# A change to a kernel

A Trainium2 kernel in raw Bass for eight cores. Each change is traced through the code before it is run; then its result is given, and at the end why.

## The inputs

From the reference program:

~~~python
kernel_name = 'mk_recurrent_d1_jaxref_1024_f14e6c'
~~~

The reference program's inputs, by name, type and shape, before any split over the cores:

~~~text
L0_attn_x: float32 [4, 4096, 1024]
L0_attn_Wq: float32 [1024, 1024]
L0_attn_bq: float32 [1024]
L0_attn_Wk: float32 [1024, 1024]
L0_attn_bk: float32 [1024]
L0_attn_Wv: float32 [1024, 1024]
L0_attn_bv: float32 [1024]
L0_attn_Wo: float32 [1024, 1024]
L0_attn_norm_w: float32 [64]
L0_ffn_gate_w: float32 [8, 1024]
L0_ffn_gate_b: float32 [8]
L0_ffn_expert_w: float32 [8, 1024, 1024]
L0_ffn_expert_b: float32 [8, 1024]
~~~

## The kernel

This version passes the check below. Parts that the changes do not touch are left out, as marked.

~~~python
import numpy as np
import ml_dtypes
import concourse.bass as bass
import concourse.mybir as mybir
from concourse.bass_utils import run_bass_kernel_spmd
from contextlib import ExitStack
F32 = mybir.dt.float32
BF16 = mybir.dt.bfloat16
U32 = mybir.dt.uint32
AF = mybir.ActivationFunctionType
ALU = mybir.AluOpType
AX = mybir.AxisListType
# ... lines 13 to 18 left out
def make_cfg(S=4096, D=1024, NH=16, NE=8):
# ... lines 20 to 29 left out
def build_program(cfg):
    nc = bass.Bass("TRN2", target_bir_lowering=False)
    S, D, KI, C2, RC = cfg["S"], cfg["D"], cfg["KI"], cfg["C2"], cfg["RC"]
    SO, RCO, NE, NQG = cfg["SO"], cfg["RCO"], cfg["NE"], cfg["NQG"]
    NG = S // 512
    NGO = SO // 512
    NTILE = (2 * SO + 127 * NE) // 128
# ... lines 37 to 44 left out
    gb_d = dt("gb", [128, NE], F32, kind="ExternalInput")
# ... lines 46 to 48 left out
    bv_d = dt("bv_bc", [128, D], F32, kind="ExternalInput")
# ... lines 50 to 53 left out
    mk_d = dt("masks_h", [2, 128, 128], BF16, kind="ExternalInput")
    rm_d = dt("rmat", [2, 128, 128], BF16, kind="ExternalInput")
    rt_d = dt("rtab", [128, 128], F32, kind="ExternalInput")
    ti_d = dt("tokid", [128, 4 * RCO], U32, kind="ExternalInput")
    s0_d = dt("slots0", [NTILE * 128, 2], U32, kind="ExternalInput")
    qsp_d = dt("qsp", [C2, 128, SO], BF16)
    ksp_d = dt("ksp", [C2, 128, S], BF16)
    vsp_d = dt("vsp", [C2, 128, S], BF16)
# ... lines 62 to 64 left out
    slot_d = dt("slots", [NTILE * 128, 2], U32)
    y_d = [dt(f"ysum{i}", [SO + 128, 512], F32) for i in range(2)]
    out_d = dt("out", [SO, D], F32, kind="ExternalOutput")
    tiles = []
    for g in range(NG):
        tiles += [(g, "K", q) for q in range(4)]
        if g < NGO:
            tiles += [(g, "Q", q) for q in range(4)]
        tiles += [(g, "V", r) for r in range(4)]
    NT = len(tiles)
    n_kq = np.cumsum([t[1] != "V" for t in tiles])
    n_q = np.cumsum([t[1] == "Q" for t in tiles])
    n_v = np.cumsum([t[1] == "V" for t in tiles])
    NKQ = int(n_kq[-1])
    last_q = max(n for n in range(NT) if tiles[n][1] == "Q")
    last_k = max(n for n in range(NT) if tiles[n][1] == "K")
# ... lines 81 to 83 left out
        for qg in range(NQG):
# ... lines 85 to 156 left out
    sem = lambda name: es.enter_context(nc.semaphore(name))
    with es:
# ... lines 159 to 162 left out
        sb2 = sbt("sb2", 33824, BF16)
        ident = sbt("ident", 128, BF16)
        ones4 = sbt("ones4", 4, BF16)
        masks = sbt("masks", 2 * 128, BF16)
        rmat = sbt("rmat", 2 * 128, BF16)
        rtab = sbt("rtab", 128, F32)
        tokid = sbt("tokid", 4 * RCO, U32)
        st_rs = sbt("st_rs", RC, F32)
        st_nb = sbt("st_nb", RC, F32)
        bqT = sbt("bqT", C2, F32)
        bkT = sbt("bkT", C2, F32)
        gb_bc = sbt("gb_bc", NE, F32)
        nw4 = sbt("nw4", 4, F32)
        bst = sbt("bst", 2 * 2 * 6, F32)
        mv = sbt("mv", 2 * 4 * 2, F32)
        lnv = sbt("lnv", 4, F32)
        vk = sbt("vk", 64, F32)
        rk2 = [sbt(f"rk2_{i}", 64, F32) for i in range(2)]
        gw_sb = sbt("gw_sb", KI * NE, BF16)
# ... lines 182 to 188 left out
        cst = sbt("cst", 4, F32)
        mkp = sbt("mkp", 2 * RCO * NE - NE, BF16)
        def f32(t, a, n):
            return t[:, a:a + 2 * n].bitcast(F32)
        wk, wv, wq = we[0:2], we[2:4], we[4:6]
        xnT = [we[6][:, :], we[7][:, :]]
        xbuf = [f32(we[8 + i // 2], 2048 * (i % 2), 1024) for i in range(8)]
        rope = [f32(we[12 + i], 0, 2048) for i in range(2)]
        tb = [f32(we[14 + i], 0, 2048) for i in range(2)]
# ... lines 198 to 205 stand in the diff
        RE = RCO * NE
        L, W, O1, O2, PRE, POS = (
            f32(sb2, 23552 + 2 * RE * i, RE) for i in range(6))
        XE = f32(sb2, 25088, NTILE * NE)
        TE = f32(sb2, 25712, NE * 16)
        TB = f32(sb2, 25968, NE * NE)
        MK = mkp[:, RE - NE:2 * RE - NE]
        M1, M2, R1, R2, DD, EX, DN, P1, P2 = (
            f32(sb2, 26224 + 2 * RCO * i, RCO) for i in range(9))
        CNT, TL, TS, TEND = (f32(sb2, 26512 + 16 * i, NE) for i in range(4))
# ... lines 216 to 222 stand in the diff
        xs = [sb2[:, 27680 + 1024 * i:28704 + 1024 * i] for i in range(2)]
        xsT = [sb2[:, 29728 + 1024 * i:30752 + 1024 * i] for i in range(2)]
        yst = [f32(sb2, 31776 + 1024 * i, 512) for i in range(2)]
        zero = f32(sb2, 27680, 1024)
        woT = sb2[:, 0:8192]
        xnr = [f32(sb2, 18432 + 2048 * i, 1024) for i in range(2)]
# ... lines 229 to 233 left out
        def pst(name, cols, dtp):
            return es.enter_context(nc.psum_tensor(name, [128, cols], dtp))
        p01, p23, p45 = (pst(n, 1024, F32) for n in ("p01", "p23", "p45"))
        p6 = pst("p6", 512, F32)
        pbt = pst("pbt", 1024, BF16)
        ptri = [p01, p23, p45]
        pz = p6
        pmo = pbt[:, :].bitcast(F32)
        s_id, s_const, s_bv, s_small, s_set, s_mk, s_rc = (
            sem(n) for n in ("ident", "const", "ld_bv", "small", "cst_set",
                             "ld_masks", "ld_routing"))
        s_wk = [sem(f"ld_wk{i}") for i in range(4)]
        s_wq = [sem(f"ld_wq{i}") for i in range(4)]
        s_wv = [sem(f"ld_wv{i}") for i in range(2)]
# ... lines 248 to 256 stand in the diff
        s_pj, s_sq, s_var, s_rot, s_add = (
            sem(n) for n in ("proj", "sq", "var", "rot", "added"))
        s_vk, s_rk = sem("vk"), sem("rk2")
        s_lq, s_rq = sem("rq_log"), sem("rq2")
        s_vb, s_vm = sem("v_biased"), sem("v_scaled")
        s_kst = [sem(f"kq_stored{i}") for i in range(4)]
        s_vout = [sem(f"v_stored{i}") for i in range(3)]
        s_rqo = [sem(f"rq_stored{i}") for i in range(2)]
        s_lg, s_le, s_rt, s_ge, s_rm = (
            sem(n) for n in ("logits", "logits_out", "routed", "gate_exp",
                             "prefix"))
        s_zf, s_sca, s_sid = sem("slots_set"), sem("slots"), sem("ld_slots")
# ... lines 269 to 274 stand in the diff
            sem(n) for n in ("scores", "act_sq", "dve_cp", "dve_sq",
                             "pool_sq", "masked", "av"))
        s_zc = sem("z_copied")
        s_zout = [sem(f"z_stored{i}") for i in range(2)]
        s_xg = [sem(f"ld_xs{i}") for i in range(2)]
        s_mt, s_mh, s_me = sem("xs_turned"), sem("half_tile"), sem("chunk_out")
        s_yo = [sem(f"y_stored{i}") for i in range(2)]
        s_yg = [sem(f"ld_y{i}") for i in range(4)]
        s_xc = [sem(f"ld_xc{i}") for i in range(4)]
        s_zr = sem("ld_z")
        s_eb, s_o = sem("bias_mm"), sem("o_mm")
        s_t2, s_sil, s_xr, s_s, s_pr = (
            sem(n) for n in ("gated_y", "silu", "xn_row", "s_row",
                             "gated"))
        s_fin = [sem(f"final{i}") for i in range(2)]
        s_out = [sem(f"out{i}") for i in range(4)]
# ... lines 291 to 296 left out
        def load_x(E, rc):
            if rc >= 8:
                E.wait_ge(s_xn, rc - 7)
# ... lines 300 to 302 left out
        def load_rope(E, g):
            if g >= 2:
                E.wait_ge(s_rot, 4 * int(n_kq[last_tile(g - 2)]))
            E.dma_start(
                out=rope[g % 2].rearrange("p (j r) -> p j r", j=4),
                in_=rope_d[:, :, g * 512:(g + 1) * 512].rearrange(
                    "j p r -> p j r")).then_inc(s_rope[g % 2], 16)
        def store_xn(E, rc):
# ... lines 311 to 316 stand in the diff
                E.wait_ge(s_av, first_step[(w - 1, 0)])
            E.dma_start(out=kTw[sl], in_=ksp_d[w, :, :]
                        ).then_inc(s_kv[sl], 16)
            E.dma_start(out=v_w[sl], in_=vsp_d[w, :, :]
                        ).then_inc(s_kv[sl], 16)
        def wait_projections(E):
            E.wait_ge(s_var, NKQ)
            E.wait_ge(s_gt, 2)
            E.wait_ge(s_rt, RT_END)
            for i in range(4):
                E.wait_ge(s_kst[i], 16 * (NKQ // 4))
                E.wait_ge(s_xno[i], 16 * RCO // 4)
            for i in range(3):
                E.wait_ge(s_vout[i], 16 * ((RC // 2 + 2 - i) // 3))
            for i in range(2):
                E.wait_ge(s_rqo[i], 16 * (2 * NGO))
        def load_q(E, n):
            w, qg = divmod(n, NQG)
            if n >= 4:
                E.wait_ge(s_sc, first_step[divmod(n - 3, NQG)])
            E.dma_start(out=qT[n % 4],
                        in_=qsp_d[w, :, qg * 512:(qg + 1) * 512]
                        ).then_inc(s_qT[n % 4], 16)
        def load_rqb(E, n):
            w, qg = divmod(n, NQG)
            if n >= 2:
                E.wait_ge(s_zc, n - 1)
            for u in range(2):
                E.dma_start(
                    out=rqb[n % 2][64 * u:64 * u + 64, :],
                    in_=rq2_d[2 * w + u:2 * w + u + 1,
                              qg * 512:(qg + 1) * 512]
                    .broadcast_to([64, 512])).then_inc(s_rqb[n % 2], 16)
        def store_z(E, n):
            w, qg = divmod(n, NQG)
            E.wait_ge(s_zc, n + 1)
            E.dma_start(out=zsp_d[w, :, qg * 512:(qg + 1) * 512],
# ... lines 354 to 369 left out
        def sync_program(E):
# ... lines 371 to 373 left out
                load_x(E, rc)
            E.dma_start(out=ones4[:, :], in_=o4_d[:, :]).then_inc(s_const, 16)
            E.dma_start(out=bqT[:, :], in_=bqT_d[:, :]).then_inc(s_const, 16)
# ... lines 377 to 402 stand in the diff
                    load_x(E, 4 * g + 8 + q)
                if kind != "V":
                    m = int(n_kq[n]) - 1
                    E.wait_ge(s_add, 2 * m + 2)
                    to = ksp_d if kind == "K" else qsp_d
# ... lines 408 to 411 left out
                    ).then_inc(s_kst[m % 4], 16)
                if kind == "Q":
# ... lines 414 to 418 left out
                if kind == "V":
                    rc = 4 * g + q
                    if q % 2 == 1:
                        j = rc // 2
                        E.wait_ge(s_vm, 2 * rc + 2)
                        E.dma_start(
                            out=vsp_d[:, :, j * 256:(j + 1) * 256].rearrange(
# ... lines 426 to 435 stand in the diff
                            out=sidx[:, :].rearrange("p (k o) -> p k o", o=2),
# ... lines 437 to 445 stand in the diff
                if b - 1 in start_of and start_of[b - 1] >= 1:
                    n = start_of[b - 1]
                    if n + 3 < NQ:
                        load_q(E, n + 3)
                if b - 3 in start_of and 1 <= start_of[b - 3] < NQ - 1:
                    load_rqb(E, start_of[b - 3] + 1)
# ... lines 452 to 465 left out
            for rc in range(RCO):
                E.wait_ge(s_fin[rc % 2], rc // 2 + 1)
                E.dma_start(out=out_d[rc * 128:(rc + 1) * 128, :],
                            in_=yo[rc % 4]).then_inc(s_out[rc % 4], 16)
                if rc + 4 < RCO:
# ... lines 471 to 482 stand in the diff
        def pe_slot_free(E, n):
            if n >= 3:
                if tiles[n - 3][1] == "V":
# ... lines 486 to 488 left out
                    E.wait_ge(s_rot, 4 * int(n_kq[n - 3]))
        def pe_kq(E, n):
# ... lines 491 to 497 stand in the diff
                for ki in range(KI):
                    mm = E.matmul(
                        ptri[n % 3][:, eo * 512:(eo + 1) * 512],
                        w[c // 4][:, c % 4 * D + ki * 128:
                                  c % 4 * D + ki * 128 + 128],
                        xnT[g % 2][:, ki * 512:(ki + 1) * 512],
                        start=(ki == 0), stop=(ki == KI - 1))
                mm.then_inc(s_pj, 1)
        def pe_var(E, n):
            g, kind, q = tiles[n]
            m = int(n_kq[n]) - 1
            if m == 0:
# ... lines 510 to 515 stand in the diff
                    if g == NGO + 1:
                        E.wait_ge(s_rt, RT_PRE)
                for b in range(4):
                    for eo in range(2):
                        mm = E.matmul(
                            p6[:, b * 16 + 4 * q:b * 16 + 4 * q + 4],
# ... lines 522 to 524 left out
            else:
# ... lines 526 to 530 left out
                for eo in range(2):
                    mm = E.matmul(p6[0:4, :], ones4[:, :],
                                  sqb[m % 3][:, eo * 512:(eo + 1) * 512],
                                  start=(eo == 0), stop=(eo == 1))
            mm.then_inc(s_var, 1)
        def pe_v(E, n):
# ... lines 537 to 540 left out
            for half in range(2):
                for ki in range(KI):
                    mm = E.matmul(
                        ptri[n % 3][:, half * 512:(half + 1) * 512],
                        xnT[g % 2][:, ki * 512 + r * 128:
                                   ki * 512 + r * 128 + 128],
                        wv[half][:, ki * 512:(ki + 1) * 512],
                        start=(ki == 0), stop=(ki == KI - 1))
                mm.then_inc(s_pj, 1)
        def pe_logits(E, g, r):
# ... lines 551 to 554 left out
            for ki in range(KI):
                mm = E.matmul(
                    p6[:, r * NE:(r + 1) * NE],
                    xnT[g % 2][:, ki * 512 + r * 128:
                               ki * 512 + r * 128 + 128],
                    gw_sb[:, ki * NE:(ki + 1) * NE],
                    start=(ki == 0), stop=(ki == KI - 1))
            if r == 3:
                mm.then_inc(s_lg, 1)
        def pe_prefix(E):
            E.wait_ge(s_vk, NGO + 1)
            E.wait_ge(s_rc, 48)
            E.wait_ge(s_rt, RT_MK)
            RE = RCO * NE
            E.matmul(p6[:, 128:128 + RE], rmat[:, 0:128], MK,
                     start=True, stop=False)
            for d in range(1, RCO):
                E.matmul(p6[:, 128:128 + RE], rmat[:, 128:256],
                         mkp[:, RE - NE - NE * d:2 * RE - NE - NE * d],
                         start=False, stop=(d == RCO - 1))
            for rc in range(RCO):
                mm = E.matmul(p6[:, 256:256 + NE], rmat[:, 128:256],
                              MK[:, rc * NE:(rc + 1) * NE],
                              start=(rc == 0), stop=(rc == RCO - 1))
# ... lines 579 to 585 stand in the diff
            for j in range(8):
                rc = 8 * h + j
                mm = E.transpose(pbt[0:NE, j * 128:(j + 1) * 128],
                                 gd[:, rc * NE:(rc + 1) * NE], ident[:, :])
            mm.then_inc(s_gT, 1)
        def pe_scores(E, i):
            w, qg, kn, kb, off, mask, who = steps[i]
# ... lines 593 to 600 stand in the diff
                else:
                    E.wait_ge(s_cpy, int(n_cpy[i - 3]))
            for u in range(2):
                mm = E.matmul(
                    ptri[i % 3][:, u * 512 + off:(u + 1) * 512],
                    kTw[w % 2][64 * u:64 * u + 64, kb * 128:(kb + 1) * 128],
                    qT[n % 4][64 * u:64 * u + 64, off:512],
                    start=True, stop=True, tile_position=(64 * u, 0))
            mm.then_inc(s_sc, 1)
        def pe_av(E, i):
            w, qg, kn, kb, off, mask, who = steps[i]
            n = w * NQG + qg
            if mask is not None:
                E.wait_ge(s_mask, int(n_mask[i]))
            elif who == "A":
                E.wait_ge(s_act, int(n_act[i]))
            elif who == "V":
                E.wait_ge(s_own, int(n_own_sq[i]))
            else:
# ... lines 620 to 625 stand in the diff
                    v_w[w % 2][:, kb * 128 + u * 64:kb * 128 + u * 64 + 64],
                    pat[i % 6][:, u * 512 + off:(u + 1) * 512],
                    start=(kn == 0), stop=(kn == last_kn[qg]),
                    tile_position=(0, 64 * u), skip_group_check=True)
            mm.then_inc(s_av, 1)
        def pe_turn(E, c):
# ... lines 632 to 635 left out
            for ki in range(KI):
                mm = E.transpose(pbt[:, ki * 128:(ki + 1) * 128],
                                 xs[k % 2][:, ki * 128:(ki + 1) * 128],
                                 ident[:, :])
            mm.then_inc(s_mt, 1)
        def pe_half(E, c, te):
            kind, k, half = chunks[c]
            at = [E.to_reg(te * 2 + WE_BASE + 8192 * (half * KI + ki))
                  for ki in range(KI)]
            E.wait_ge(s_me, c)
            for ki in range(KI):
                mm = E.matmul(pmo, xsT[k % 2][:, ki * 128:(ki + 1) * 128],
                              we[half * KI + ki][:, bass.ds(te, 512)],
                              start=(ki == 0), stop=(ki == KI - 1))
                E.free_register(at[ki])
            mm.then_inc(s_mh, 1)
        def tensor_program(E):
# ... lines 653 to 661 left out
                if n >= 1 and tiles[n - 1][1] != "V":
                    pe_var(E, n - 1)
                if g + 1 < NG:
                    if n + 1 < NT and kind != "V" and tiles[n + 1][1] == "V":
# ... lines 666 to 673 left out
                if tiles[n] == (NGO, "V", 1):
                    pe_prefix(E)
                if tiles[n] == (NG - 1, "K", 1):
                    pe_gates(E, 0)
                if tiles[n] == (NG - 1, "V", 0):
                    pe_gates(E, 1)
            E.wait_ge(s_vb, 2 * RC)
            E.wait_ge(s_sq, 2 * NKQ)
            E.wait_ge(s_rot, 4 * NKQ)
            E.wait_ge(s_vk, NG)
# ... lines 684 to 693 left out
            for b in range(len(chunk_at)):
# ... lines 695 to 700 left out
                for c in chunk_at[b]:
# ... lines 702 to 706 left out
                    else:
                        if c == 1:
                            E.wait_ge(s_we, 16 * 2 * KI)
# ... lines 710 to 715 left out
            for rc in range(RCO):
                if rc >= 1:
                    E.wait_ge(s_t2, rc)
                for half in range(2):
                    mm = E.matmul(p45[:, half * 512:(half + 1) * 512],
# ... lines 721 to 723 left out
                mm.then_inc(s_eb, 1)
# ... lines 725 to 730 left out
                for half in range(2):
                    for hp in range(C2):
                        mm = E.matmul(
                            ptri[rc % 2][:, half * 512:(half + 1) * 512],
                            zall[hp][:, rc * 128:(rc + 1) * 128],
                            woT[:, hp * D + half * 512:
# ... lines 737 to 756 stand in the diff
                    E.wait_ge(s_xno[rc % 4], 16 * (rc // 4))
            E.activation(xnbf[rc % 4], xbuf[rc % 8], AF.Identity,
                         scale=st_rs[:, rc:rc + 1], bias=st_nb[:, rc:rc + 1]
                         ).then_inc(s_xn, 1)
        def act_xnT(E, rc):
            g, r = divmod(rc, 4)
            E.wait_ge(s_tr, rc + 1)
            if g >= 2 and r == 0:
                E.wait_ge(s_pj, 2 * last_tile(g - 2) + 2)
                if g - 2 < NGO:
                    E.wait_ge(s_lg, g - 1)
            E.copy(xnT[g % 2].rearrange("p (k n) -> p k n", k=KI)
                   [:, :, r * 128:(r + 1) * 128],
                   pbt[:, :].rearrange("p (k n) -> p k n", k=KI)
                   ).then_inc(s_xnT, 1)
        def act_rope(E, g):
            E.wait_ge(s_rope[g % 2], 16 * (g // 2 + 1))
            for j in range(4):
                R = rope[g % 2][:, 512 * j:512 * j + 512]
                E.activation(R, R, AF.Copy, scale=nw4[:, j:j + 1]
                             ).then_inc(s_nw, 1)
        def act_square(E, n):
            g, kind, q = tiles[n]
            m = int(n_kq[n]) - 1
            b = bqT if kind == "Q" else bkT
            if m >= 3:
                E.wait_ge(s_var, m - 2)
            for eo in range(2):
                E.wait_ge(s_pj, 2 * n + eo + 1)
                E.activation(sqb[m % 3][:, eo * 512:(eo + 1) * 512],
                             ptri[n % 3][:, eo * 512:(eo + 1) * 512],
                             AF.Square, bias=b[:, 2 * q + eo:2 * q + eo + 1]
                             ).then_inc(s_sq, 1)
        def act_rq(E, n):
            k = int(n_q[n]) - 1
            E.wait_ge(s_var, int(n_kq[n]))
            if k >= 2:
                E.wait_ge(s_rq, k - 1)
            E.activation(lnq[k % 2][0:4, :], p6[0:4, :], AF.Ln,
                         bias=cst[0:4, 1:2], scale=cst[0:4, 2:3]
# ... lines 797 to 800 left out
            E.activation(rq2[k % 2][0:4, :], lnq[k % 2][0:4, :], AF.Exp,
                         scale=-1.0).then_inc(s_rq, 1)
        def act_gates(E, h):
            E.wait_ge(s_gT, h + 1)
            E.copy(gt_sb[0:NE, h * 1024:(h + 1) * 1024], pbt[0:NE, :]
# ... lines 806 to 815 left out
        def act_chunk(E, c):
            kind, k, half = chunks[c]
            if kind == "T":
                E.wait_ge(s_mt, k + 1)
                E.copy(xsT[k % 2], pbt[:, :]).then_inc(s_me, 1)
            else:
                j = int(n_half[c]) - 1
                E.wait_ge(s_mh, j + 1)
                if k >= 1:
                    E.wait_ge(s_yo[half], 16 * k)
                E.activation(yst[half], pmo, AF.Copy, scale=gate_of(k)
# ... lines 827 to 851 stand in the diff
                            act_norm(E, 4 * g + 7)
                    if kind == "V":
                        act_xnT(E, 4 * g + 4 + q)
                    if kind == "V" and q == 3:
                        act_rope(E, g + 1)
                if tiles[n] == (1, "K", 0):
# ... lines 858 to 862 left out
                    E.dma_start(out=xn_d[SO:SO + 128, :],
                                in_=sb2[:, 27680:28704]).then_inc(s_az, 16)
                if g in (1, 2) and kind == "K" and q in (1, 3):
# ... lines 866 to 870 left out
                if tiles[n] == (NGO, "V", 0):
                    E.wait_ge(s_rt, RT_DD)
                    E.activation(EX, DD, AF.Exp).then_inc(s_ge, 1)
                if tiles[n] == (NG - 1, "K", 2):
# ... lines 875 to 883 stand in the diff
                    if w >= 1 and w + 1 < C2:
                        load_kv(E, w + 1)
                if b < NB:
# ... lines 887 to 892 left out
            for rc in range(RCO):
# ... lines 894 to 896 left out
                E.activation(xnr[rc % 2], xc[rc % 4], AF.Identity,
                             scale=st_rs[:, rc:rc + 1],
                             bias=st_nb[:, rc:rc + 1]).then_inc(s_xr, 1)
                E.wait_ge(s_t2, rc + 1)
                E.activation(y1[rc], y1[rc], AF.Silu).then_inc(s_sil, 1)
        def dve_stats(E, rc):
            g, r = divmod(rc, 4)
            B = bst[:, 12 * (rc % 2):12 * (rc % 2) + 12]
            E.wait_ge(s_x[rc % 8], 16 * (rc // 8 + 1))
            if rc >= 2:
                E.wait_ge(s_mv, rc - 1)
            for h in range(2):
                E.bn_stats(B[:, 6 * h:6 * h + 6],
                           xbuf[rc % 8][:, 512 * h:512 * h + 512]
# ... lines 911 to 927 stand in the diff
            b = bqT if kind == "Q" else bkT
            if m == 0:
                E.wait_ge(s_const, 16 * 4)
# ... lines 931 to 933 left out
            for j in range(4):
# ... lines 935 to 937 left out
                E.scalar_tensor_tensor(
# ... lines 939 to 942 left out
                    ALU.add, ALU.mult).then_inc(s_rot, 1)
        def dve_rk2(E, g):
            n = [i for i in range(NT) if tiles[i] == (g, "K", 3)][0]
            E.wait_ge(s_var, int(n_kq[n]))
            E.tensor_scalar(vk[:, :], p6[:, 0:64], 1.0 / 64, EPS_RMS,
                            ALU.mult, ALU.add).then_inc(s_vk, 1)
# ... lines 949 to 952 left out
        def dve_v(E, n):
            g, kind, r = tiles[n]
            rc = 4 * g + r
            if rc == 0:
                E.wait_ge(s_bv, 32)
# ... lines 958 to 983 left out
        def dve_route_first(E):
            E.wait_ge(s_le, NGO)
            E.wait_ge(s_rc, 48)
# ... lines 987 to 1019 left out
        def dve_route_gates(E):
# ... lines 1021 to 1027 left out
            E.tensor_tensor(by_e(W), by_e(O1), over_e(g12[:, 0:RCO], RCO),
                            ALU.mult).then_inc(s_rt, 1)
            E.wait_ge(s_rt, 17)
            E.tensor_tensor(by_e(POS), by_e(O2),
                            over_e(g12[:, RCO:2 * RCO], RCO),
                            ALU.mult).then_inc(s_rt, 1)
            E.wait_ge(s_rt, 18)
            E.tensor_tensor(gd[:, :], W, POS, ALU.add).then_inc(s_rt, 1)
        def dve_route_counts(E):
            E.wait_ge(s_rm, 1)
            E.tensor_copy(CNT, p6[:, 256:256 + NE]).then_inc(s_rt, 1)
            E.tensor_copy(PRE, p6[:, 128:128 + RCO * NE]).then_inc(s_rt, 1)
# ... lines 1040 to 1048 left out
        def dve_route_places(E):
# ... lines 1050 to 1060 left out
            E.tensor_tensor(W, O1, POS, ALU.mult).then_inc(s_rt, 1)
# ... lines 1062 to 1064 left out
            E.tensor_tensor(W, O2, POS, ALU.mult).then_inc(s_rt, 1)
# ... lines 1066 to 1073 left out
        def dve_route_tiles(E):
# ... lines 1075 to 1081 left out
            E.tensor_scalar(tex[:, :], TX, NE - 1.0, 512.0,
                            ALU.min, ALU.mult).then_inc(s_rt, 1)
        def dve_step(E, i):
            off, who = steps[i][4], steps[i][6]
            P = both_heads(pat[i % 6], off)
            if who != "A":
# ... lines 1088 to 1092 left out
                if who == "V":
                    E.wait_ge(s_cpy, int(n_cpy[i]))
                    E.tensor_tensor(P, P, P, ALU.mult).then_inc(s_own, 1)
        def dve_z(E, n):
            w, qg = divmod(n, NQG)
            E.wait_ge(s_av, first_step[(w, qg)] + last_kn[qg] + 1)
# ... lines 1099 to 1103 left out
            else:
                E.wait_ge(s_mh, 2 * NTILE)
                z = zall[w][:, qg * 512:(qg + 1) * 512]
            E.tensor_tensor(z, pz[:, :], rqb[n % 2], ALU.mult
                            ).then_inc(s_zc, 1)
        def dve_chunk(E, c):
            kind, k, half = chunks[c]
            if kind == "T":
                E.wait_ge(s_mt, k + 1)
                E.tensor_copy(xsT[k % 2], pbt[:, :]).then_inc(s_me, 1)
            else:
# ... lines 1115 to 1118 left out
                E.tensor_single_scalar(yst[half], pmo, gate_of(k), ALU.mult
# ... lines 1120 to 1131 left out
        def vector_program(E):
            E.memset(cst[:, 0:1], EPS_LN).then_inc(s_set, 1)
            E.memset(cst[:, 1:2], EPS_RMS).then_inc(s_set, 1)
            E.memset(cst[:, 2:3], 1.0 / 64).then_inc(s_set, 1)
            E.memset(cst[:, 3:4], -0.5).then_inc(s_set, 1)
# ... lines 1137 to 1143 stand in the diff
                if kind == "V":
                    dve_v(E, n)
                else:
# ... lines 1147 to 1158 stand in the diff
                if tiles[n] == (NGO, "K", 1):
                    dve_route_first(E)
                if tiles[n] == (NGO, "K", 2):
                    dve_route_second(E)
                if tiles[n] == (NGO, "K", 3):
                    dve_route_both(E)
                if tiles[n] == (NGO, "V", 2):
                    dve_route_gates(E)
                if tiles[n] == (NGO, "V", 3):
                    dve_route_counts(E)
                if tiles[n] == (NGO + 1, "K", 0):
                    dve_route_places(E)
                if tiles[n] == (NGO + 1, "K", 1):
# ... lines 1172 to 1212 left out
        def gpsimd_program(E):
# ... lines 1214 to 1234 left out
            for n in range(NT):
                g, kind, q = tiles[n]
                if kind == "V":
# ... lines 1238 to 1242 left out
                    for half in range(2):
                        E.wait_ge(s_vb, 2 * rc + half + 1)
                        E.tensor_tensor(
# ... lines 1246 to 1254 left out
                            ALU.mult).then_inc(s_vm, 1)
                else:
# ... lines 1257 to 1259 left out
                    if m >= 4:
                        E.wait_ge(s_kst[m % 4], 16 * (m // 4))
# ... lines 1262 to 1267 left out
                if g in (NGO + 1, NGO + 2) and (kind, q) >= ("K", 1):
                    if sent == 0:
                        E.wait_ge(s_zf, 16)
                        E.wait_ge(s_rc, 48)
# ... lines 1272 to 1280 left out
                if tiles[n] == (NGO, "K", 1):
# ... lines 1282 to 1285 left out
            E.wait_ge(s_rot, 4 * NKQ)
            E.wait_ge(s_add, 2 * NKQ)
            E.wait_ge(s_sid, 16)
            E.wait_ge(s_az, 16 * 7)
            for i in range(4):
                E.wait_ge(s_xno[i], 16 * RCO // 4)
# ... lines 1292 to 1295 left out
            for b in range(len(chunk_at)):
                for i in (2 * b, 2 * b + 1):
# ... lines 1298 to 1305 left out
                    if mask is not None:
# ... lines 1307 to 1313 left out
                        if n_mask[i] == 1:
                            E.wait_ge(s_mk, 16)
# ... lines 1316 to 1349 left out
def _perm_blocks(cfg, parity):
    RC = cfg["RC"]
    return list(range(parity, RC, 2)) + list(range(1 - parity, RC, 2))
def _rope_tables(cfg, perm):
    S, DH = cfg["S"], 64
# ... lines 1355 to 1364 left out
def _consts(cfg, parity):
# ... lines 1366 to 1368 left out
    masks = np.zeros((2, 128, 128), np.float32)
    masks[0] = np.tril(np.ones((128, 128), np.float32)).T
    masks[1] = float(parity)
    rmat = np.stack([np.triu(np.ones((128, 128), np.float32), 1),
                     np.ones((128, 128), np.float32)])
    NE = cfg["NE"]
# ... lines 1375 to 1380 left out
    rtab = np.ascontiguousarray(np.broadcast_to(row[None, :], (128, 128)))
    tokid = np.zeros((128, 2, cfg["RCO"], 2), np.uint32)
# ... lines 1383 to 1388 left out
def _core_inputs(cfg, core, ins):
    S, D, KI, C2 = cfg["S"], cfg["D"], cfg["KI"], cfg["C2"]
    NE = cfg["NE"]
# ... lines 1392 to 1433 left out
    ident, ones4, masks, rmat, rtab, tokid, slots0 = _consts(cfg, parity)
# ... lines 1435 to 1441 left out
def _assemble(cfg, outs):
    S, D = cfg["S"], cfg["D"]
# ... lines 1444 to 1459 left out
~~~

## The check

Each version is built for the chip and then run in the instruction-level simulator with its race detector on. The run must end, and the outputs must be finite and agree with the reference within bounds. A version can fail by a data race, a semaphore race, a deadlock, NaN or inf, wrong values, a read of memory that it has not written, or a refusal by the build. The simulator fills memory that was never written with NaN and refuses most reads of bytes that still belong to an earlier tile.

## Change 1, to the kernel above

~~~diff
--- before.py
+++ after.py
@@ -198,8 +198,8 @@
         xnbf = [sb2[:, 1024 * i:1024 * i + 1024] for i in range(4)]
         sqb = [sb2[:, 4096 + 1024 * i:5120 + 1024 * i] for i in range(3)]
         kst = [sb2[:, 7168 + 1024 * i:8192 + 1024 * i] for i in range(4)]
-        vst = [sb2[:, a:a + 2048] for a in (11264, 29728, 31776)]
-        vtmp = [f32(sb2, 13312 + 2048 * i, 1024) for i in range(2)]
+        vst = [sb2[:, a:a + 2048] for a in (15360, 29728, 31776)]
+        vtmp = [f32(sb2, 11264 + 2048 * i, 1024) for i in range(2)]
         lnq = [f32(sb2, 17408 + 1024 * i, 512) for i in range(2)]
         rq2 = [f32(sb2, 19456 + 1024 * i, 512) for i in range(2)]
         bv_bc = f32(sb2, 21504, D)
@@ -216,7 +216,7 @@
         TX = f32(sb2, 26576, NTILE)
         kTw = [sb2[:, 8192 * i:8192 * i + 4096] for i in range(2)]
         v_w = [sb2[:, 8192 * i + 4096:8192 * i + 8192] for i in range(2)]
-        qT = [sb2[:, 16384 + 512 * i:16896 + 512 * i] for i in range(4)]
+        qT = [sb2[:, a:a + 512] for a in (17408, 17920, 16384, 16896)]
         pat = [sb2[:, 18432 + 1024 * i:19456 + 1024 * i] for i in range(6)]
         rqb = [f32(sb2, 24576 + 1024 * i, 512) for i in range(2)]
         zst = [sb2[:, 26656 + 512 * i:27168 + 512 * i] for i in range(2)]
@@ -248,9 +248,10 @@
         s_wo = sem("ld_wo")
         s_we = sem("ld_we")
         s_x = [sem(f"ld_x{i}") for i in range(8)]
-        s_bst, s_mv, s_lnl, s_rs, s_nb, s_xn, s_tr, s_xnT = (
+        s_bst, s_mv, s_lnl, s_rs, s_nb, s_xn, s_tr, s_xnT, s_xnV = (
             sem(n) for n in ("ln_stats", "ln_mv", "ln_log", "ln_rs", "ln_nb",
-                             "ln_xn", "transposed", "xnT"))
+                             "ln_xn", "transposed", "xnT", "xnT_by_dve"))
+        s_warm = sem("table_warm")
         s_xno = [sem(f"xn_stored{i}") for i in range(4)]
         s_rope = [sem(f"ld_rope{i}") for i in range(2)]
         s_nw = sem("rope_scaled")
@@ -269,6 +270,8 @@
         s_z0, s_az = sem("zeros"), sem("sums_zeroed")
         s_gT, s_gt = sem("gate_turned"), sem("gate_T")
         s_kv = [sem(f"ld_kv{i}") for i in range(2)]
+        s_k0 = [sem(f"ld_first_k{i}") for i in range(NQG)]
+        s_v0 = [sem(f"ld_first_v{i}") for i in range(NQG)]
         s_qT = [sem(f"ld_q{i}") for i in range(4)]
         s_rqb = [sem(f"ld_rqb{i}") for i in range(2)]
         s_sc, s_act, s_cpy, s_own, s_pool, s_mask, s_av = (
@@ -311,6 +314,15 @@
             E.wait_ge(s_xn, rc + 1)
             E.dma_start(out=xn_d[rc * 128:(rc + 1) * 128, :],
                         in_=xnbf[rc % 4]).then_inc(s_xno[rc % 4], 16)
+        def quarter(t, j):
+            return t.rearrange("p (h c) -> p h c", h=2)[
+                :, :, j * 512:(j + 1) * 512]
+        def load_first_k(E, j):
+            E.dma_start(out=quarter(kTw[0], j), in_=quarter(ksp_d[0], j)
+                        ).then_inc(s_k0[j], 16)
+        def load_first_v(E, j):
+            E.dma_start(out=quarter(v_w[0], j), in_=quarter(vsp_d[0], j)
+                        ).then_inc(s_v0[j], 16)
         def load_kv(E, w):
             sl = w % 2
             if w >= 2:
@@ -377,26 +389,36 @@
             E.dma_start(out=bkT[:, :], in_=bkT_d[:, :]).then_inc(s_const, 16)
             E.dma_start(out=nw4[:, :], in_=nw_d[:, :]).then_inc(s_const, 16)
             load_rope(E, 0)
-            E.dma_start(out=bv_bc, in_=bv_d[:, :]).then_inc(s_bv, 16)
-            E.dma_start(out=gb_bc[:, :], in_=gb_d[:, :]).then_inc(s_bv, 16)
             for rc in range(4, 8):
                 load_x(E, rc)
-            load_rope(E, 1)
-            E.dma_start(
-                out=masks[:, :].rearrange("p (c q) -> p c q", c=2),
-                in_=mk_d.rearrange("c p q -> p c q")
-            ).then_inc(s_mk, 16)
-            E.dma_start(
-                out=rmat[:, :].rearrange("p (c q) -> p c q", c=2),
-                in_=rm_d.rearrange("c p q -> p c q")
-            ).then_inc(s_rc, 16)
-            E.dma_start(out=rtab[:, :], in_=rt_d[:, :]).then_inc(s_rc, 16)
-            E.dma_start(out=tokid[:, :], in_=ti_d[:, :]).then_inc(s_rc, 16)
-            E.dma_start(out=slot_d.rearrange("(p k) o -> p (k o)", p=128),
-                        in_=s0_d.rearrange("(p k) o -> p (k o)", p=128)
-                        ).then_inc(s_zf, 16)
             for r in range(4):
                 store_xn(E, r)
+            def later(E, n):
+                if tiles[n] == (0, "K", 0):
+                    E.dma_start(out=bv_bc, in_=bv_d[:, :]).then_inc(s_bv, 16)
+                    E.dma_start(out=gb_bc[:, :], in_=gb_d[:, :]
+                                ).then_inc(s_bv, 16)
+                if tiles[n] == (0, "Q", 0):
+                    load_rope(E, 1)
+                if tiles[n] == (1, "K", 0):
+                    E.dma_start(
+                        out=rmat[:, :].rearrange("p (c q) -> p c q", c=2),
+                        in_=rm_d.rearrange("c p q -> p c q")
+                    ).then_inc(s_rc, 16)
+                    E.dma_start(out=rtab[:, :], in_=rt_d[:, :]
+                                ).then_inc(s_rc, 16)
+                if tiles[n] == (1, "K", 2):
+                    E.dma_start(out=tokid[:, :], in_=ti_d[:, :]
+                                ).then_inc(s_rc, 16)
+                    E.dma_start(
+                        out=slot_d.rearrange("(p k) o -> p (k o)", p=128),
+                        in_=s0_d.rearrange("(p k) o -> p (k o)", p=128)
+                    ).then_inc(s_zf, 16)
+                if tiles[n] == (1, "Q", 0):
+                    E.dma_start(
+                        out=masks[:, :].rearrange("p (c q) -> p c q", c=2),
+                        in_=mk_d.rearrange("c p q -> p c q")
+                    ).then_inc(s_mk, 16)
             for n in range(NT):
                 g, kind, q = tiles[n]
                 if kind == "K" and 4 * g + 8 + q < RC:
@@ -426,10 +448,26 @@
                                 "w p c -> p w c"),
                             in_=vst[j % 3].rearrange("p (w c) -> p w c", w=C2)
                         ).then_inc(s_vout[j % 3], 16)
+                    if g == NG - 1 and q == 1:
+                        E.wait_ge(s_tr, RC)
+                        E.wait_ge(s_var, NKQ)
+                        for i in range(4):
+                            E.wait_ge(s_xno[i], 16 * RCO // 4)
+                            E.wait_ge(s_kst[i], 16 * (NKQ // 4))
+                        load_first_k(E, 0)
+                        load_q(E, 0)
+                        for j in range(3):
+                            if j >= 1:
+                                load_first_k(E, j)
+                            load_first_v(E, j)
+                        load_first_k(E, 3)
+                        load_q(E, 1)
                     if g + 1 < NGO:
                         store_xn(E, 4 * g + 4 + q)
                     if q == 3 and g + 2 < NG:
                         load_rope(E, g + 2)
+                later(E, n)
+                if kind == "V":
                     if g == NG - 2 and q == 3:
                         E.wait_ge(s_sca, 16 * 2 * RCO)
                         E.dma_start(
@@ -437,9 +475,10 @@
                             in_=slot_d.rearrange("(k p) o -> p k o", p=128)
                         ).then_inc(s_sid, 16)
             wait_projections(E)
-            for n in range(2):
-                load_q(E, n)
-                load_rqb(E, n)
+            load_first_v(E, 3)
+            load_rqb(E, 0)
+            load_kv(E, 1)
+            load_rqb(E, 1)
             for n in range(2, 4):
                 load_q(E, n)
             for b in range(len(chunk_at) + 2):
@@ -471,12 +510,18 @@
                     load_xc(E, rc + 4)
             for i in range(4):
                 E.wait_ge(s_out[i], 16 * (RCO // 4))
+        def turned(rc):
+            return pbt[:, :] if rc >= 4 or rc % 2 == 0 else p6[:, :].bitcast(BF16)
         def pe_transposes(E, rc):
             E.wait_ge(s_xn, rc + 1)
-            if rc >= 1:
-                E.wait_ge(s_xnT, rc)
+            if rc == 2:
+                E.wait_ge(s_xnT, 1)
+            elif rc == 3:
+                E.wait_ge(s_xnV, 1)
+            elif rc >= 4:
+                E.wait_ge(s_xnT, rc - 2)
             for ki in range(KI):
-                mm = E.transpose(pbt[:, ki * 128:(ki + 1) * 128],
+                mm = E.transpose(turned(rc)[:, ki * 128:(ki + 1) * 128],
                                  xnbf[rc % 4][:, ki * 128:(ki + 1) * 128],
                                  ident[:, :])
             mm.then_inc(s_tr, 1)
@@ -491,7 +536,9 @@
             g, kind, q = tiles[n]
             w, s_load = (wk, s_wk) if kind == "K" else (wq, s_wq)
             E.wait_ge(s_load[q], 16)
-            E.wait_ge(s_xnT, 4 * g + 4)
+            E.wait_ge(s_xnT, 4 * g + 2)
+            if g == 0:
+                E.wait_ge(s_xnV, 2)
             pe_slot_free(E, n)
             for eo in range(2):
                 c = 2 * q + eo
@@ -510,6 +557,8 @@
                 E.wait_ge(s_const, 16 * 4)
             E.wait_ge(s_sq, 2 * m + 2)
             if kind == "K":
+                if m == 0:
+                    E.wait_ge(s_xnV, 2)
                 if q == 0 and g >= 1:
                     E.wait_ge(s_vk, g)
                     E.wait_ge(s_le, min(g, NGO))
@@ -579,7 +628,7 @@
             mm.then_inc(s_rm, 1)
         def pe_gates(E, h):
             if h == 0:
-                E.wait_ge(s_xnT, RC)
+                E.wait_ge(s_xnT, RC - 2)
                 E.wait_ge(s_rt, RT_GD)
             else:
                 E.wait_ge(s_gt, 1)
@@ -593,8 +642,10 @@
             n = w * NQG + qg
             if kn == 0:
                 E.wait_ge(s_qT[n % 4], 16 * (n // 4 + 1))
-                if qg == 0:
-                    E.wait_ge(s_kv[w % 2], 32 * (w // 2 + 1))
+                if w == 0:
+                    E.wait_ge(s_k0[qg], 16)
+                elif qg == 0:
+                    E.wait_ge(s_kv[w % 2], 32 * ((w + 1) // 2))
             if i >= 3:
                 if steps[i - 3][6] == "A":
                     E.wait_ge(s_act, int(n_act[i - 3]))
@@ -620,6 +671,8 @@
                 E.wait_ge(s_pool, int(n_pool[i]))
             if kn == 0 and n >= 1:
                 E.wait_ge(s_zc, n)
+            if kn == 0 and w == 0:
+                E.wait_ge(s_v0[qg], 16)
             for u in range(2):
                 mm = E.matmul(
                     pz[64 * u:64 * u + 64, off:512],
@@ -737,20 +790,28 @@
                                 hp * D + half * 512 + 512],
                             start=(hp == 0), stop=(hp == C2 - 1))
                 mm.then_inc(s_o, 1)
+        def after_ln(g):
+            return g + 4
+        def act_rstd_first(E, r):
+            E.wait_ge(s_mv, r + 1)
+            E.activation(lnv[:, r:r + 1], mv[:, 2 * r + 1:2 * r + 2], AF.Ln,
+                         bias=cst[:, 0:1]).then_inc(s_lnl, 1)
+            E.wait_ge(s_lnl, r + 1)
+            E.activation(st_rs[:, r:r + 1], lnv[:, r:r + 1], AF.Exp,
+                         scale=cst[:, 3:4]).then_inc(s_rs, 1)
         def act_rstd(E, g):
             V = mv[:, 8 * (g % 2):8 * (g % 2) + 8].rearrange(
                 "p (r t) -> p r t", t=2)
             E.wait_ge(s_mv, 4 * g + 4)
-            if g >= 1:
-                E.wait_ge(s_rs, g)
+            E.wait_ge(s_rs, after_ln(g - 1))
             E.activation(lnv[:, :], V[:, :, 1], AF.Ln, bias=cst[:, 0:1]
                          ).then_inc(s_lnl, 1)
-            E.wait_ge(s_lnl, g + 1)
+            E.wait_ge(s_lnl, after_ln(g))
             E.activation(st_rs[:, 4 * g:4 * g + 4], lnv[:, :], AF.Exp,
                          scale=cst[:, 3:4]).then_inc(s_rs, 1)
         def act_norm(E, rc):
             g = rc // 4
-            E.wait_ge(s_nb, g + 1)
+            E.wait_ge(s_nb, rc + 1 if g == 0 else after_ln(g))
             if rc >= 4:
                 E.wait_ge(s_tr, rc - 3)
                 if rc - 4 < RCO:
@@ -827,25 +888,32 @@
                              ).then_inc(s_me, 1)
         def scalar_program(E):
             E.wait_ge(s_set, 5)
-            act_rstd(E, 0)
+            E.activation(lnv[:, 0:1], cst[:, 2:3], AF.Ln).then_inc(s_warm, 1)
+            E.wait_ge(s_warm, 1)
             for r in range(4):
+                act_rstd_first(E, r)
                 act_norm(E, r)
-            for r in range(4):
-                act_xnT(E, r)
+                if r == 1:
+                    act_xnT(E, 0)
+            act_xnT(E, 2)
             E.wait_ge(s_const, 16 * 4)
             act_rope(E, 0)
             for n in range(NT):
                 g, kind, q = tiles[n]
+                if tiles[n] == (0, "Q", 3):
+                    act_norm(E, 4)
+                    act_norm(E, 5)
                 if kind != "V":
                     act_square(E, n)
                 if n >= 1 and tiles[n - 1][1] == "Q":
                     act_rq(E, n - 1)
+                if tiles[n] == (0, "Q", 2):
+                    act_rstd(E, 1)
+                if tiles[n] in ((0, "V", 0), (0, "V", 1)):
+                    act_norm(E, 6 + q)
                 if g + 1 < NG:
-                    if kind == "K" and q == (3 if g == 0 else 0):
+                    if kind == "K" and q == 0 and g >= 1:
                         act_rstd(E, g + 1)
-                    if kind == "K" and q == 3 and g == 0:
-                        for r in range(4):
-                            act_norm(E, 4 + r)
                     if kind == "K" and q >= 1 and g >= 1:
                         act_norm(E, 4 * g + 3 + q)
                         if q == 3:
@@ -875,9 +943,6 @@
                     act_gates(E, 0)
                 if tiles[n] == (NG - 1, "V", 1):
                     act_gates(E, 1)
-            wait_projections(E)
-            load_kv(E, 0)
-            load_kv(E, 1)
             for b in range(len(chunk_at)):
                 if b - 3 in start_of and start_of[b - 3] % NQG == 0:
                     w = start_of[b - 3] // NQG
@@ -911,17 +976,28 @@
                            ).then_inc(s_bst, 1)
             E.wait_ge(s_bst, 2 * rc + 2)
             if g >= 2:
-                E.wait_ge(s_nb, g - 1)
+                E.wait_ge(s_nb, after_ln(g - 2))
             E.bn_aggr(mv[:, 8 * (g % 2) + 2 * r:8 * (g % 2) + 2 * r + 2],
                       B.rearrange("p (h s) -> p h s", h=2)
                       ).then_inc(s_mv, 1)
         def dve_nb(E, g):
             V = mv[:, 8 * (g % 2):8 * (g % 2) + 8].rearrange(
                 "p (r t) -> p r t", t=2)
-            E.wait_ge(s_rs, g + 1)
+            E.wait_ge(s_rs, after_ln(g))
             E.scalar_tensor_tensor(st_nb[:, 4 * g:4 * g + 4], V[:, :, 0],
                                    -1.0, st_rs[:, 4 * g:4 * g + 4],
                                    ALU.mult, ALU.mult).then_inc(s_nb, 1)
+        def dve_nb_first(E, r):
+            E.wait_ge(s_rs, r + 1)
+            E.scalar_tensor_tensor(st_nb[:, r:r + 1], mv[:, 2 * r:2 * r + 1],
+                                   -1.0, st_rs[:, r:r + 1],
+                                   ALU.mult, ALU.mult).then_inc(s_nb, 1)
+        def dve_xnT(E, rc):
+            E.wait_ge(s_tr, rc + 1)
+            E.tensor_copy(xnT[0].rearrange("p (k n) -> p k n", k=KI)
+                          [:, :, rc * 128:(rc + 1) * 128],
+                          turned(rc).rearrange("p (k n) -> p k n", k=KI)
+                          ).then_inc(s_xnV, 1)
         def dve_rot(E, n):
             g, kind, q = tiles[n]
             m = int(n_kq[n]) - 1
@@ -1137,7 +1213,9 @@
             E.memset(mkp[:, 0:RCO * NE - NE], 0.0).then_inc(s_set, 1)
             for r in range(4):
                 dve_stats(E, r)
-            dve_nb(E, 0)
+                dve_nb_first(E, r)
+            dve_xnT(E, 1)
+            dve_xnT(E, 3)
             E.memset(zero, 0.0).then_inc(s_z0, 1)
             for n in range(NT):
                 g, kind, q = tiles[n]
@@ -1147,12 +1225,13 @@
                     dve_rot(E, n)
                 if n >= 1 and tiles[n - 1][1:] == ("K", 3):
                     dve_rk2(E, g)
-                if g == 0 and kind == "K":
-                    dve_stats(E, 4 + q)
+                if g == 0 and kind == "Q" and q < 2:
+                    dve_stats(E, 4 + 2 * q)
+                    dve_stats(E, 5 + 2 * q)
                 if g + 2 < NG and kind == "V":
                     dve_stats(E, 4 * g + 8 + q)
-                if (g + 1 < NG and kind == "K"
-                        and q == (3 if g == 0 else 0)):
+                if (g + 1 < NG and q == (2 if g == 0 else 0)
+                        and kind == ("Q" if g == 0 else "K")):
                     dve_nb(E, g + 1)
                 if g < NGO and kind == "V" and q == 3:
                     dve_logits(E, g)
~~~

### Trace

1. The diff, in order.
- `vst[0]` moves to columns 15360-17408, `vtmp` to 11264-15360. `qT` becomes 17408, 17920, 16384, 16896.
- New semaphores: `s_xnV`, `s_warm`, `s_k0`, `s_v0`.
- `quarter`, `load_first_k` and `load_first_v` fill `kTw[0]` and `v_w[0]` in four pieces.
- Constant loads move into `later`.
- At `(NG-1, V, 1)` sync issues early K, V and Q loads. `load_first_v(3)`, `load_rqb` and `load_kv(1)` follow `wait_projections`; ACT loses its wait and both `load_kv` calls.
- `turned` puts transposes 1 and 3 into `p6`, copied by DVE. `s_xnT` counts drop by 2.
- Scores wait on `s_k0` and `s_kv`, AV on `s_v0`.
- Layer norm of group 0 goes row by row; group 1's moves to Q and V tiles.

2. Group 0 layer norm. Could the new ACT and DVE order lock? DVE runs stats r, then `dve_nb_first(r)`, which waits for `s_rs >= r+1`. ACT raises `s_rs` to r+1 after `s_mv >= r+1`, then `act_norm` waits for `s_nb >= r+1`. For r = 0 and r = 3 each side needs only an earlier step of the other. After four rows `s_rs` = `s_nb` = 4. `after_ln(1)` = 5, `after_ln(7)` = 11, one increment per later group. `act_rstd(1)` waits for `s_rs >= 4`, which also protects `lnv`. The warm Ln writes `lnv[:,0:1]` and is followed by `s_warm >= 1`. This closes.

3. Transposes. PE does row 0 into `pbt`, row 1 into `p6`, row 2 after `s_xnT >= 1`, row 3 after `s_xnV >= 1`. ACT copies row 0 after norm 1, and row 2 last; DVE copies rows 1 and 3 after all four `nb_first`. None of those needs a later transpose. `p6` is 512 fp32 columns, so its BF16 view has 1024, matching eight blocks of 128. A bf16 read from PSUM by VectorE is legal by the Trainium skill's PSUM page. `s_xnT` is 2 after group 0, hence `4*g + 2` and `rc - 2` from row 4; at the end it is RC-2 = 30, as `pe_gates` asks. The first variance matmul into `p6` comes after `s_xnV >= 2`. The bank has one reader at a time here.

4. Group 1. DVE runs stats 4, 5 at `(0,Q,0)`, 6, 7 at `(0,Q,1)`, and `dve_nb(1)` at `(0,Q,2)`. ACT runs `act_rstd(1)` at `(0,Q,2)` after its square, norms 4, 5 at `(0,Q,3)`, and 6, 7 at V,0 and V,1 before the matching `act_xnT`. DVE's wait at Q,2 is met by ACT work that does not depend on it. Closed.

5. Delayed constants. `s_rc` reaches 48 at `(1,K,2)`; the first printed uses, in `pe_prefix` and the routing, are in group NGO. `s_bv` gets 32 after `(0,K,0)`, before `dve_v` needs it. `load_rope(1)` at `(0,Q,0)` precedes `act_rope(1)` at `(0,V,3)`. Sync's waits up to those points are for the same or earlier tiles. No cycle appears.

6. Overlays of the early loads. With S = 4096, NG = 8, RC = 32; `ksp_d` halves are 2048 columns. `kTw[0]` (0-4096) covers `xnbf`: readers end by `s_tr >= RC` and the `s_xno` waits. `v_w[0]` (4096-8192) covers `sqb` and `kst[0]`: `s_var >= NKQ` and the `s_kst` waits. `qT[0]`, `qT[1]` (17408-18432) cover `lnq[0]`, whose last reader is the Exp that raises `s_rq`. The Q store that sync must order behind `s_rq` stands in left-out lines; the Q tiles finished four groups earlier. `vst[0]` now at 15360-17408 is not touched by these loads; `qT[2]`, `qT[3]` and `load_kv(1)` come after `wait_projections`.

7. DRAM sources of the early loads. `ksp_d` and `qsp_d` are stored under `s_kst[m % 4]`, and the block waits for `16 * (NKQ // 4)` on all four. So K and Q data have landed. What about `vsp_d`, stored under `s_vout[j % 3]`? The whole new block shows waits on `s_tr`, `s_var`, `s_xno` and `s_kst`, none on `s_vout`.

8. Could an ordering be inherited? Before the block at rc = 29, j = 14, sync waits for `s_vm >= 60`. Pool has three `vst` slots, so filling slot j%3 for j = 14 requires store 11 to be finished; j = 13 requires 10, j = 12 requires 9. Pool's lines 1238-1242 are left out, but slot reuse demands no more than that. Thus stores j <= 11 are inherited. Store 12 is tested only by the refill for j = 15, at rc = 30, after this point.

9. Which stores do the loads read? `quarter(vsp_d[0], j)` takes columns 512j..512j+511 of each half. Quarter 0: columns 0-511 and 2048-2559, stores 0, 1, 8, 9. Quarter 1: stores 2, 3, 10, 11. Both closed by step 8. Quarter 2: 1024-1535 and 3072-3583. Store j writes `j * 256`, so 3072 is j = 12 and 3328 is j = 13. These were issued by sync at `(6,V,1)` and `(6,V,3)`. `load_first_v(2)` reads them with no completion wait.

10. Does the shared SP queue order them? The Trainium skill's DMA page says that a DMA reading what an earlier DMA wrote may see stale bytes even on the same engine and queue; only the full completion semaphore orders them. `s_kst` and `s_xno` are counts of other DMAs, and neither stands behind `s_vout`. The `s_sca` wait counts slot scatters, and at `(NG-2,V,3)` it comes around the issue of store 13, so it cannot show that store landed. `wait_projections`, which has the `s_vout` waits, now runs after these loads. The access stays unordered.

11. Attention counts. w = 1 waits for 32 on `s_kv[1]`, w = 2 for 32 on `s_kv[0]`, w = 3 for 64; `load_kv(0)` is gone, so the sums agree. Quarter qg is waited for before block row qg first needs it, through `s_k0[qg]` and `s_v0[qg]`. No deadlock is seen.

12. Weighing. The norm, transpose and overlay changes close. The remaining fault is the DRAM read-after-write on `vsp_d` columns 3072-3583 between stores 12, 13 and `load_first_v(2)`. No printed wait orders it, so the race detector should report it, even though on the clock those stores have probably landed and values would look right.

Verdict before the run: it fails with a data race (chance of passing: 8 in 100).

### Result

The version passed the check. It also gave the right result on a Trainium2 chip.

## Why change 1 passed

A near version failed with a data race:

~~~text
RaceCondition: Single-core race (core 0)
READ(s_sb2) without proper synchronization with prior op WRITE(s_sb2) that updates ld_kv0 to 16, but this READ only waited on ld_kv0 >= 0. The prior op is SDMA packets on HWDGE queue of Activation (qActDynamicHW) engines 0,1,2,3,4,5,6,7,8,9,10,11,12,13,14,15 (#7 on engine 0).
Prior Instruction I-12412 : ACT DMACopy out=[dt.bfloat16@s_sb2_set:[[33824, 128], [1, 4096]]] in=[dt.bfloat16@ksp_set+1048576:[[4096, 128], [1, 4096]]] queue=qActDynamicHW mode=Copy oob_is_err=True cce_op=AluOpType.bypass single_packet=False ant_dge_precooked=True  update:S[ld_kv0]+=16
[cut]
~~~

From that version to this one:

~~~diff
--- before.py
+++ after.py
@@ -646,5 +646,5 @@
                     E.wait_ge(s_k0[qg], 16)
                 elif qg == 0:
-                    E.wait_ge(s_kv[w % 2], 32 * ((w - 1) // 2 + w % 2))
+                    E.wait_ge(s_kv[w % 2], 32 * ((w + 1) // 2))
             if i >= 3:
                 if steps[i - 3][6] == "A":
~~~

The near version differs only in the count for `s_kv`. `load_kv(E, 0)` is gone and the first K and V quarters signal `s_k0` and `s_v0`, so the first increments on `s_kv[0]` come from w = 2. The near formula `32 * ((w - 1) // 2 + w % 2)` gives 32, 0, 64 for w = 1, 2, 3. The zero is the message's `ld_kv0 >= 0`. The blamed copy's offset 1048576 is 2 * 128 * 4096, the w = 2 slice of `ksp_d`, written into `kTw[0]`; the reader is likely the w = 2 scores. `32 * ((w + 1) // 2)` gives 32, 32, 64, the totals the remaining loads produce.

The other delicate place is `load_first_v(E, 2)`, which reads what V stores 12 and 13 wrote. Before it sync waits `s_kst[i]` to `16 * (NKQ // 4)`, that is 16 * 12 with NKQ = 48. That includes the four K stores of the last group, issued on the same queue after both V stores. By the Trainium skill's DMA page, each engine's semaphore increment is a strongly ordered write that lands after every earlier write from that engine. With 128 partitions on 16 engines, likely for those K stores too, their full counts imply the V data. That rule, with this wait, orders the load behind both stores if the K stores use all 16 engines. How the checker models it is not shown.

The trace in hindsight. Step 10 went wrong: "`s_kst` and `s_xno` are counts of other DMAs, and neither stands behind `s_vout`." It applied the rule for two data transfers with no wait and did not ask what a later DMA's completed semaphore proves about earlier writes on the same engines. The printed code had the issue order and the wait: V stores 12 and 13 go out in group 6, the last K stores in group 7, and the new block waits for all of `s_kst` before `load_first_v`. The same DMA page warns that a later store on fewer engines would prove less, so the engine split needed checking.

Step 9's column sums are right, but "no completion wait" is true only of `s_vout`. Step 12's expected race report therefore does not follow. Step 11 recounted `s_kv` correctly, where the near version failed.

To carry over. When loads move ahead of their own completion wait, check whether a later DMA's full count, issued on the same queue after the needed stores and using all their engines, already proves that they landed. When a load is taken off a semaphore, recompute every remaining threshold, one slot and round at a time.
